# A change to a kernel

A Trainium2 kernel in raw Bass. Each change is traced through the code before it is run; then its result is given, and at the end why.

## The inputs

From the reference program:

~~~python
kernel_name = 'mk_hybrid_d1_jaxref_r8_a42d21'
~~~

The reference program's inputs, by name, type and shape:

~~~text
L0_attn_a_u: float32 [16, 256, 128]
L0_attn_a_W_in: float32 [548, 128]
L0_attn_a_conv_w: float32 [288, 1, 4]
L0_attn_a_conv_b: float32 [288]
L0_attn_a_dt_bias: float32 [4]
L0_attn_a_A_log: float32 [4]
L0_attn_a_D: float32 [4]
L0_attn_a_norm_w: float32 [256]
L0_attn_a_W_out: float32 [128, 256]
L0_attn_b_Win: float32 [512, 128]
L0_attn_b_A_log: float32 [256, 16]
L0_attn_b_WB: float32 [16, 128]
L0_attn_b_WC: float32 [16, 128]
L0_attn_b_Wdt: float32 [256, 128]
L0_attn_b_bdt: float32 [256]
L0_attn_b_dt_bias: float32 [256]
L0_attn_b_gamma: float32 [256]
L0_attn_b_beta: float32 [256]
L0_attn_b_Wout: float32 [128, 256]
L0_ffn_wqkv: float32 [2, 128, 1536]
L0_ffn_q_scale: float32 [2, 64]
L0_ffn_k_scale: float32 [2, 64]
L0_ffn_wo: float32 [2, 512, 128]
L0_ffn_ln_g: float32 [2, 128]
L0_ffn_ln_b: float32 [2, 128]
L0_ffn_w1: float32 [2, 128, 682]
L0_ffn_b1: float32 [2, 682]
L0_ffn_w2: float32 [2, 341, 128]
L0_ffn_b2: float32 [2, 128]
~~~

## The kernel

This version passes the check below. Parts that the changes do not touch are left out, as marked.

~~~python
import numpy as np
import concourse.bass as bass
from concourse import mybir
from contextlib import ExitStack
D, SEQ, BATCH = 128, 256, 16
NT = 2 * SEQ
PAIRS = BATCH // 2
NTOK = BATCH * SEQ
HEADS, DH, WINDOW, DEPTH = 8, 64, 64, 2
INNER = HEADS * DH
HID = 341
HID_TILES = [(0, 128), (128, 128), (256, HID - 256)]
DI = 256
NS = 16
# ... lines 15 to 23 left out
    at, out = 0, {}
# ... lines 25 to 28 left out
FIRST, N_FIRST = layout([
# ... lines 30 to 34 left out
REST, N_REST = layout(
# ... lines 36 to 39 left out
BF, N_BF = layout([("ident16", 128), ("band", 256), ("causal", 384), ("sel", 32 * 128)])
def program(nc, x_in, first_in, rest_in, bf_in, out):
# ... lines 42 to 44 left out
    with ctx:
# ... lines 46 to 49 left out
        X = sb("X", [128, NTOK])
        first = sb("first", [128, N_FIRST])
        rest = sb("rest", [128, N_REST])
        tabs16 = sb("tabs16", [128, N_BF], bf16)
        def F(name, a=0, b=None, p=128):
            at, n = FIRST[name]
            return first[0:p, at + a:at + (n if b is None else b)]
        def W(name, a=0, b=None, p0=0, p=128):
            at, n = REST[name]
            return rest[p0:p, at + a:at + (n if b is None else b)]
# ... lines 60 to 76 left out
        psum = ctx.enter_context(nc.psum_tensor("psum", [128, 8, 512], f32))
        bank = [psum[:, k, :] for k in range(8)]
        STAT = bank[7]
# ... lines 80 to 82 left out
        LRS2 = sb("LRS2", [128, NT])
        CEN2 = sb("CEN2", [128, NT])
        LSQ2 = sb("LSQ2", [128, NT])
# ... lines 86 to 94 left out
        eps_col = sb("eps_col", [128, 1])
        unscale_col = sb("unscale_col", [128, 1])
        a_exp = sb("a_exp", [128, 16])
        sg_bias = sb("sg_bias", [128, 2 * NS])
        th_bias = sb("th_bias", [128, 2 * NS])
        dt_bias_b = sb("dt_bias_b", [128, 2])
        out_bias_b = sb("out_bias_b", [128, 1])
        tab = sb("tab", [128, DEPTH, 2, 4, DH])
        b1f = sb("b1f", [128, DEPTH, 6])
        in_first = sem("in_first")
        in_x = sem("in_x")
        in_rest = sem("in_rest")
        pre_a = sem("pre_a")
        pre_aexp = sem("pre_aexp")
        pre_ps = sem("pre_ps")
        pre_b = sem("pre_b")
        ZS = shared("ssd", [128, 2, NT])
        Y = shared("ssd", [128, 2, NT])
        YS = shared("ssd", [128, 2, NT])
# ... lines 114 to 120 left out
        SEG_BANK, Y_BANK, CB_BANK, X_BANK = (bank[0], bank[1]), (bank[2], bank[3]), bank[4], (bank[6], bank[5])
# ... lines 122 to 124 left out
        XN = shared("ssd", [128, 2, SEQ + CONV - 1])
# ... lines 126 to 137 left out
        a_xt = sem("a_xt")
# ... lines 139 to 147 left out
        a_yd = sem("a_yd")
# ... lines 149 to 151 left out
        a_log = sem("a_log")
# ... lines 153 to 155 left out
        a_x = sem("a_x")
        SLOTS = DEPTH * PAIRS
        R = shared("layers", [128, NTOK])
        QKT = [shared("layers", [128, 8, NT]) for _ in range(2)]
        VT = [shared("layers", [128, 6, INNER]) for _ in range(2)]
        OT = [shared("layers", [128, 4, NT]) for _ in range(2)]
# ... lines 162 to 175 left out
        GE = shared("layers", [128, 3, NT])
        S_BANK, P_BANK, O_BANK = (bank[0], bank[1]), bank[2], bank[0][:, 256:512]
# ... lines 178 to 217 left out
        inner, outer = Norm("fi"), Norm("fo")
# ... lines 219 to 232 left out
        HS = shared("mamba", [128, DEEP, NT])
        CS = shared("mamba", [128, 2, NT])
# ... lines 235 to 240 stand in the diff
        m_rg = sem("m_rg")
        m_ab = sem("m_ab")
# ... lines 243 to 252 left out
        m_zs = sem("m_zs")
# ... lines 254 to 270 left out
        m_g = sem("m_g")
        m_mean = sem("m_mean")
        m_cen = sem("m_cen")
        m_sq = sem("m_sq")
        m_var = sem("m_var")
        m_log = sem("m_log")
        m_rs = sem("m_rs")
        m_n = sem("m_n")
        m_out = sem("m_out")
        m_x = sem("m_x")
# ... lines 281 to 283 left out
        class Slot:
            def __init__(self, eng, ph, i, j, last=None):
                self.eng, self.ph, self.i, self.j = eng, ph, i, j
                last = j if last is None else last
                self.looped = not isinstance(i, int)
                self.post = 1 <= j and last <= SLOTS
                self.pre = -1 <= j and last <= SLOTS - 2
                self.ahead = last + 2 < SLOTS
                self.outer = last + 2 < PAIRS
                self.last = last
            def has(self, m):
                return 0 <= self.j + m and self.last + m < SLOTS
            def side(self, m=0):
                return (self.j + m) % 2
            def layer(self, m):
                assert (self.j + m) // PAIRS == (self.last + m) // PAIRS
                return (self.j + m) // PAIRS
            def tokens(self, m):
                at = (self.j + m) % PAIRS * NT
                return bass.ds(self.i * (2 * NT) + at, NT) if self.looped else slice(at, at + NT)
            def wait_ge(self, semaphore, per, n, slot=0):
                self.count(semaphore, 2 * per, per * (SLOTS * self.ph + self.j + slot) + n)
            def wait_pair(self, semaphore, slot):
                self.count(semaphore, 2, PAIRS * self.ph + (self.j + slot) % PAIRS + 1)
            def count(self, semaphore, per_turn, const):
                if not self.looped:
                    if const > 0:
                        self.eng.wait_ge(semaphore, const)
                else:
                    assert const > 0
                    self.eng.wait_ge(semaphore, self.i * per_turn + const)
            def heads(self, g):
# ... lines 316 to 322 stand in the diff
                    slot(Slot(eng, ph, i, j, j + 2))
            for n in range(6, PAIRS + 1):
                slot(Slot(eng, ph, 0, n))
            with eng.Fori(0, PAIRS // 2 - 2) as i:
                for j in (PAIRS + 1, PAIRS + 2):
                    slot(Slot(eng, ph, i, j, j + PAIRS - 6))
            for n in range(SLOTS - 3, SLOTS + 1):
                slot(Slot(eng, ph, 0, n))
        class Turn:
            def __init__(self, eng, i, j):
                self.eng, self.i, self.j = eng, i, j
                self.looped = not isinstance(i, int)
                self.states = 0 <= j < PAIRS
# ... lines 336 to 341 stand in the diff
                    assert const > 0
                    self.eng.wait_ge(semaphore, self.i * (2 * per) + const)
                elif const > 0:
                    self.eng.wait_ge(semaphore, const)
            def tokens(self, m):
                at = (self.j + m) * NT
                return bass.ds(self.i * (2 * NT) + at, NT) if self.looped else slice(at, at + NT)
        def pairs(eng, turn):
            turn(Turn(eng, 0, -1))
            turn(Turn(eng, 0, 0))
            with eng.Fori(0, PAIRS // 2 - 1) as i:
# ... lines 353 to 366 stand in the diff
            h -= behind + FIRST_ITEM
            m, h = (1, h) if h >= 0 else (0, h + 8 * SPACING)
# ... lines 369 to 371 left out
        def _(sp_):
            sp_.dma_start(first[:, :], first_in).then_inc(in_first, 16)
            sp_.dma_start(X[:, :], x_in).then_inc(in_x, 16)
            sp_.dma_start(tabs16[:, :], bf_in).then_inc(in_first, 16)
            sp_.dma_start(rest[:, :], rest_in).then_inc(in_rest, 16)
# ... lines 377 to 392 left out
        def _(pool):
            pool.wait_ge(in_first, 32)
            def pool_heads(t):
# ... lines 396 to 400 left out
            def decays(t):
                t.wait_ge(a_adt, 1, 1)
                for q in range(8):
                    b, h = divmod(q, SSD_HEADS)
                    t.wait_ge(a_seg, 8, q - 1)
                    a = adt[:, t.j % 2, :].rearrange("p (b t h) -> p b t h", b=2, t=2)[:, b, :, h:h + 1]
                    nc.gpsimd.tensor_tensor(AM[:, q % 2, 0:2, :], F("strict").rearrange("p (t s) -> p t s", t=2),
# ... lines 408 to 414 stand in the diff
            def scaled(k, m, n):
                k.wait_ge(f_rope, 8, n + 1, slot=m)
                k.wait_ge(f_sr, 8, n + 1, slot=m)
                heads = CQ[:, n % 2, :].rearrange("p (h d) -> p h d", d=DH)
                nc.gpsimd.tensor_tensor(heads, heads, SR[:, n % 2, :].unsqueeze(2).to_broadcast([128, HEADS, DH]),
# ... lines 420 to 426 left out
            def square_centred(wait, norm, centred, square):
                wait(norm.cen)
                nc.gpsimd.tensor_tensor(square, centred, centred, ALU.mult).then_inc(norm.sq, 1)
            def pool_slot(k):
# ... lines 431 to 434 left out
                for g in range(8):
# ... lines 436 to 441 left out
                    if k.outer and g == 0:
                        square_centred(outer_at, outer, CEN2[:, :], LSQ2[:, :])
                    if k.post and g == 2:
# ... lines 445 to 451 stand in the diff
                t.wait_ge(m_cs, NS, s + 1)
                t.wait_ge(m_hs, STEPS, k + 1)
# ... lines 454 to 462 left out
            def pool_turn(t):
                for k in range(STEPS):
                    if t.states:
                        if k >= 2:
# ... lines 467 to 472 stand in the diff
                        t.wait_ge(m_ln, 1, 1, pair=1)
                        t.wait_ge(m_lost, 1, 1, pair=1)
                        nc.gpsimd.tensor_tensor(LV[:, :, :], LV[:, :, :], AV[:, :, :], ALU.subtract).then_inc(m_l1p, 1)
                    if k == 18:
                        t.wait_ge(m_l1p, 1, 1, pair=1)
                        t.wait_ge(m_max, 2, 2, pair=1)
                        nc.gpsimd.tensor_tensor(LV[:, :, :], LV[:, :, :], PV[:, :, :], ALU.add).then_inc(m_dt, 1)
# ... lines 480 to 484 left out
                for late in range(2):
                    if t.after:
                        weighted_input(t, late, pair=1)
# ... lines 488 to 494 stand in the diff
            mm = nc.tensor.matmul
            pe.wait_ge(in_first, 32)
# ... lines 497 to 534 left out
            def a_pe_beginning(t, h):
                if h == 2:
                    t.wait_ge(ln_out, 1, 1, pair=1)
                    t.wait_ge(a_xt, 4, 4)
                    for tt in range(4):
                        b, tile = divmod(tt, 2)
                        last = mm(X_BANK[1][:, 4 * tt:4 * tt + 4], XN[:, b, 3 + 128 * tile:131 + 128 * tile],
# ... lines 542 to 555 left out
                elif h in (14, 15):
                    part = h - 14
                    t.wait_ge(a_act, 6, 5 + part, pair=1)
                    for tt in (2 * part, 2 * part + 1):
                        for k in range(2):
                            at = 256 * (tt % 2) + 128 * k
                            last = nc.tensor.transpose(X_BANK[1 - part][:, at:at + 128],
                                                       XA[(t.j + 1) % 2][:, k, 128 * tt:128 * tt + 128], F("ident"))
                    last.then_inc(a_xtp, 1)
            def a_pe_ending(t, h):
                if h in (4, 5):
                    half = h - 4
# ... lines 568 to 581 stand in the diff
                for h in range(16):
                    if t.states and h % 2 == 0:
# ... lines 584 to 590 left out
                    if t.before:
                        a_pe_ending(t, h)
                    if t.after:
# ... lines 594 to 616 stand in the diff
                if j == 0:
                    k.wait_ge(f_qkt, 8, 4 * b + 4, slot=m)
            def scores(k, m, g):
# ... lines 620 to 623 left out
                for tile in range(2):
                    cols = slice(128 * tile, 128 * tile + 128)
                    for window in range(2):
                        at = first_key + 128 * tile + 64 * window
                        seen = first_key + (64 + 64 * window if tile else 0)
                        for s, rows in halves:
                            last = mm(s[64 * window:64 * window + 64, cols], q[rows, at:at + 64], key[rows, seen:seen + 128],
# ... lines 631 to 633 left out
            def flip(k, m, g):
                k.wait_ge(f_rp, 8, g + 1, slot=m)
                k.wait_ge(f_pta, 8, g, slot=m)
                for r in range(2):
                    for tile in range(2):
                        at = 256 * r + 128 * tile
                        last = nc.tensor.transpose(P_BANK[:, at:at + 128],
                                                   P[:, 2 * (g % 2) + r, 128 * tile:128 * tile + 128], F("ident"))
                last.then_inc(f_ptp, 1)
            def weigh(k, m, g, following):
# ... lines 644 to 655 left out
                for r, (o, head, pt) in enumerate(halves):
                    if r and following:
                        wait_scores(k, *following)
                    last = mm(o[:, 192:256], v[:, 2 * b + 1, head], pt[:, 192:256], start=True, stop=True)
                last.then_inc(f_pv, 1)
            def out_projection(k, half):
# ... lines 662 to 666 left out
                for j in (2 * half, 2 * half + 1):
                    last = mm(STAT, W(f"wo{l}", 128 * j, 128 * j + 128), OT[k.side(-1)][:, j, :], start=j == 0, stop=j == 3)
# ... lines 669 to 676 left out
            def hidden(k, half, m, done):
                at, size = HID_TILES[m]
# ... lines 679 to 698 left out
            def down_projection(k, m):
                size = HID_TILES[m][1]
                k.wait_ge(f_ga, 3, max(m, 1) + 1, slot=-1)
                last = mm(STAT, W(f"w2{k.layer(-1)}", 128 * m, 128 * m + 128, p=size), GE[0:size, m, :],
# ... lines 703 to 716 stand in the diff
                    k.wait_ge(f_h, 1, 1, slot=m)
                k.wait_ge(f_prod, 8, n - 1, slot=m)
                mm(QK_BANK[n % 2], HA[k.side(m)][:, 128 * tt:128 * tt + 128],
                   W(f"wqkv{k.layer(m)}", INNER * part, INNER * part + INNER), start=True, stop=True).then_inc(f_pj, 1)
            def project_v(k, tt):
# ... lines 722 to 728 left out
                mm(V_BANK, HA[k.side(1)][:, 128 * tt:128 * tt + 128], W(f"wqkv{k.layer(1)}", 2 * INNER, 3 * INNER),
                   start=True, stop=True).then_inc(f_vp, 1)
            def to_features(k, m, n):
# ... lines 732 to 734 left out
                for c in range(4):
# ... lines 736 to 742 stand in the diff
                    outer_var(k)
# ... lines 744 to 768 left out
            def pe_slot(k):
                for g in range(8):
                    if k.heads(g - 1):
                        if k.heads(g + 1):
                            k.wait_ge(f_nb, 16, 2 * k.heads(g + 1)[1] + 1, slot=k.heads(g + 1)[0])
# ... lines 774 to 779 stand in the diff
                        flip(k, *k.heads(g))
                    for h in range(4 * g, 4 * g + 4):
# ... lines 782 to 787 stand in the diff
                mm(dst, T16("sel", 128 * column, 128 * column + 128, p=96), BS[(t.j + pair) % 2][:, :],
                   start=True, stop=True).then_inc(done, 1)
# ... lines 790 to 793 left out
                spread(t, k // 2, B_BANK[k % 2], m_bb, pair)
# ... lines 795 to 818 stand in the diff
                    mm(SIDE, F("mean128"), X[:, t.tokens(1)], start=True, stop=True).then_inc(ln_mean, 1)
                elif k == 4:
                    pe_wait_ln(t, ln_sq)
                    mm(SIDE, F("mean128"), LSQ[:, :], start=True, stop=True).then_inc(ln_var, 1)
                elif k in (9, 10):
# ... lines 824 to 826 left out
                    else:
                        t.wait_ge(m_log, 1, 1, pair=-1)
# ... lines 829 to 852 left out
            def pe_turn(t):
                if t.states:
                    spread_c(t, 1)
                for k in range(STEPS):
# ... lines 857 to 861 left out
                    if t.before:
# ... lines 863 to 868 stand in the diff
                    spread_b(t, 0, pair=1)
                    spread_c(t, 0, pair=1)
                    spread_b(t, 1, pair=1)
                if t.states:
# ... lines 873 to 879 stand in the diff
            A = nc.scalar.activation
            EXP_LN = "natural_log_exp_and_others"
            nc.scalar.preload_act_table_set(EXP_LN)
# ... lines 883 to 885 left out
            def a_act_ending(t, h):
                if h == 2:
                    for half in range(2):
                        t.wait_ge(a_yg, 2, half + 1, pair=-1)
# ... lines 890 to 896 stand in the diff
                if h == 15:
                    t.wait_ge(ln_var, 1, 1, pair=2)
                    A(LLOG[:, :], STAT, ACT.Ln, bias=eps_col[:, :]).then_inc(ln_log, 1)
                    t.wait_ge(ln_log, 1, 1, pair=2)
                    A(LRS[:, :], LLOG[:, :], ACT.Exp, scale=-0.5).then_inc(ln_rs, 1)
            def a_act_beginning(t, h):
# ... lines 903 to 911 left out
                elif h == 12:
# ... lines 913 to 915 left out
                    for k, dst in enumerate((BA, CA)):
                        t.wait_ge(a_cv, 4, 4, pair=1)
                        rows = slice(32 * k, 32 * k + NS)
                        A(dst[side][:, :], BCT[rows, :, :].rearrange("p b t -> p (b t)"), ACT.Silu,
                          bias=F("a_convb_bc")[rows, :]).then_inc(a_act, 1)
# ... lines 921 to 924 left out
            def a_act_turn(t):
                for h in range(16):
# ... lines 927 to 931 left out
                    if t.before:
                        a_act_ending(t, h)
                    if t.after:
# ... lines 935 to 943 stand in the diff
                A(p[:, 0:128], p[:, 0:128], ACT.Exp, bias=NB[:, s, r, 0:1], scale=-1.0, accum_out=LS[:, s, r, 0:1])
                A(p[:, 128:256], p[:, 128:256], ACT.Exp, bias=NB[:, s, r, 1:2], scale=-1.0,
# ... lines 946 to 950 left out
            def inverse_root(norm, wait, variance, root):
                wait(norm.var)
                A(root, variance, ACT.Ln, bias=eps_col[:, :]).then_inc(norm.log, 1)
                wait(norm.log)
                A(root, root, ACT.Exp, scale=-0.5).then_inc(norm.rs, 1)
            def gelus(k):
                for m, (at, size) in enumerate(HID_TILES):
                    k.wait_ge(f_g, 3, m + 1, slot=-1)
                    A(GE[0:size, m, :], HID_BANK[1][m][0:size, :], ACT.Gelu,
                      bias=b1f[0:size, k.layer(-1), 3 + m:4 + m]).then_inc(f_ge, 1)
# ... lines 961 to 968 left out
            def norms(k, m, n):
                k.wait_ge(f_ss, 8, n + 1, slot=m)
                A(SL[:, n % 2, :], SS[:, n % 2, :], ACT.Ln, scale=SS_SCALE).then_inc(f_sl, 1)
                k.wait_ge(f_sl, 8, n + 1, slot=m)
                A(SR[:, n % 2, :], SL[:, n % 2, :], ACT.Exp, bias=unscale_col[:, :], scale=-0.5).then_inc(f_sr, 1)
            def features(k, m, n):
                tt, part = divmod(n, 2)
# ... lines 976 to 982 stand in the diff
                    k.wait_pair(semaphore, 2)
                if k.outer and h == 5:
                    inverse_root(outer, outer_at, STAT, LSQ2[:, :])
                if k.post and h == 14:
                    inverse_root(inner, inner_at, STAT, LSQ[:, :])
# ... lines 988 to 1007 left out
                        act_dense(k, h)
# ... lines 1009 to 1014 stand in the diff
                if k == 7:
                    for half in range(2):
                        t.wait_ge(m_cen, 2, half + 1, pair=-1)
# ... lines 1018 to 1024 stand in the diff
                if k == 5:
                    t.wait_ge(ln_cen, 1, LN_M + 1, pair=1)
                    A(LSQ[:, :], CEN[:, :], ACT.Square).then_inc(ln_sq, 1)
                elif k == 10:
                    t.wait_ge(ln_var, 1, LN_M + 1, pair=1)
                    A(LLOG[:, :], SIDE, ACT.Ln, bias=eps_col[:, :]).then_inc(ln_log, 1)
# ... lines 1031 to 1071 left out
            def act_turn(t):
                for k in range(STEPS):
                    if t.states:
# ... lines 1075 to 1079 left out
                        A(RG[:, k % DEEP, :], d, ACT.Sigmoid, bias=sg_bias[:, c:c + 1], scale=-1.0).then_inc(m_rg, 1)
# ... lines 1081 to 1086 left out
                    if k == 10:
                        nc.scalar.preload_act_table_set(EXP_LN)
                    if t.before:
# ... lines 1090 to 1101 stand in the diff
            v = nc.vector
            TT, TS, STT = v.tensor_tensor, v.tensor_scalar, v.scalar_tensor_tensor
            v.memset(eps_col[:, :], EPS)
# ... lines 1105 to 1115 left out
            for k in range(2):
                last = TS(F("a_wout", 128 * k, 128 * k + 128), F("a_wout", 128 * k, 128 * k + 128),
# ... lines 1118 to 1121 left out
            def a_dve_ending(t, h):
                if h == 0:
                    t.wait_ge(a_y, 8, 8, pair=-1)
                    for k in range(2):
                        STT(Y[:, k, :], XA[(t.j - 1) % 2][:, k, :], F("a_d", k, k + 1), Y_BANK[k], ALU.mult, ALU.add).then_inc(a_yd, 1)
                elif h == 1:
                    for k in range(2):
                        t.wait_ge(a_yd, 2, k + 1, pair=-1)
                        TT(Y[:, k, :], Y[:, k, :], ZA[(t.j - 1) % 2][:, k, :], ALU.mult).then_inc(a_yg, 1)
                elif h == 7:
                    t.wait_ge(a_rs, 1, 1, pair=-1)
                    for k in range(2):
                        t.wait_ge(a_yg, 2, k + 1, pair=-1)
                        TT(Y[:, k, :], Y[:, k, :], LRS2[:, :], ALU.mult).then_inc(a_yn, 1)
# ... lines 1136 to 1142 stand in the diff
                    t.wait_ge(a_cv, 4, i, pair=1)
                    if i == 0:
                        t.wait_ge(a_act, 6, 4)
                        t.wait_ge(a_z, 5, 3, pair=1)
                        TS(BCT[:, :, :], src, F("a_convc", 3, 4, p=48), None, ALU.mult).then_inc(a_cv, 1)
                    else:
                        STT(BCT[:, :, i:], src[:, :, 0:SEQ - i], F("a_convc", 3 - i, 4 - i, p=48), BCT[:, :, i:],
                            ALU.mult, ALU.add).then_inc(a_cv, 1)
# ... lines 1151 to 1168 left out
            def x_times_dt(t):
                for tt in range(4):
                    t.wait_ge(a_xtp, 2, tt // 2 + 1)
                    at = 256 * (tt % 2)
# ... lines 1173 to 1208 left out
            def a_dve_turn(t):
                for h in range(16):
# ... lines 1211 to 1214 left out
                    if t.states and h % 2 == 0:
# ... lines 1216 to 1221 left out
                        TT(MM[:, q % 4, :], LM[:, q % 2, :], CBM[:, q // 4, :], ALU.mult).then_inc(a_mm, 1)
                    if t.before:
                        a_dve_ending(t, h)
                    if t.after and h:
# ... lines 1226 to 1254 stand in the diff
                   src[64:128, :].rearrange("p (b t) -> p b t", b=2)[:, :, 0:SEQ - 1], 1.0, None, ALU.mult).then_inc(done, 1)
            def maxima(k, m, g, r):
                p, s = P[:, 2 * (g % 2) + r, :], g % 2
                v.tensor_tensor_reduce(p[:, 0:128], S_BANK[r][:, 0:128], T16("band", 0, 128), -1.0, 3e38,
                                       ALU.add, ALU.min, NB[:, s, r, 0:1])
                v.tensor_tensor_reduce(p[:, 128:256], S_BANK[r][:, 128:256], T16("band", 128, 256), -1.0, 3e38,
                                       ALU.add, ALU.min, NB[:, s, r, 1:2]).then_inc(f_nb, 1)
# ... lines 1262 to 1286 left out
            def centre(norm, wait, src, mean, dst):
                wait(norm.mean)
                TT(dst, src, mean, ALU.subtract).then_inc(norm.cen, 1)
            def normalise(norm, wait, centred, root, dst):
                wait(norm.rs)
                wait(norm.cen)
                TT(dst, centred, root, ALU.mult).then_inc(norm.out, 1)
            def gated(k, m):
                size = HID_TILES[m][1]
# ... lines 1296 to 1298 left out
            def after_feed_forward(k):
# ... lines 1300 to 1302 left out
                if k.layer(-1) == DEPTH - 1:
                    k.wait_ge(f_r2, 1, 1, slot=-1)
                    xs = X[:, k.tokens(-1)]
                    TT(xs, xs, r, ALU.add).then_inc(f_x, 1)
            def shift_ahead(k):
                if k.layer(2):
                    k.wait_ge(f_r2, 1, 1, slot=2 - PAIRS)
                else:
                    k.wait_pair(outer.out, 2)
# ... lines 1312 to 1317 stand in the diff
                k.wait_ge(f_xp, 8, n - 1, slot=m)
                x = QK_BANK[part].rearrange("p (h r d) -> p h r d", h=HEADS, r=2)
                t = tab[:, k.layer(m), tt % 2, :, :]
                TT(CQ[:, part, :].rearrange("p (h d) -> p h d", h=HEADS), QK_BANK[part].rearrange("p (h d) -> p h d", h=HEADS),
                   t[:, part, :].unsqueeze(1).to_broadcast([128, HEADS, DH]), ALU.mult)
                clipped(k, m, n)
                y = SQN[:, part, :].rearrange("p (h r d) -> p h r d", h=HEADS, r=2)
                for r in range(2):
                    sin = t[:, 2 + part, 32 * r:32 * r + 32].unsqueeze(1).to_broadcast([128, HEADS, 32])
                    last = TT(y[:, :, r, :], x[:, :, 1 - r, :], sin, ALU.mult)
                last.then_inc(f_prod, 1)
            def sums(k, m, n):
                k.wait_ge(f_sq, 8, n + 1, slot=m)
                k.wait_ge(f_sl, 8, n - 1, slot=m)
                v.reduce_sum(SM[:, n % 2, :], SQN[:, n % 2, :].rearrange("p (h d) -> p h d", d=DH), AX.X).then_inc(f_sm, 1)
# ... lines 1333 to 1339 stand in the diff
                    k.wait_pair(semaphore, 2)
                if k.ahead and h == 19:
                    shift_ahead(k)
                if k.outer and h == 2:
                    centre(outer, outer_at, X[:, k.tokens(2)], STAT, CEN2[:, :])
                if k.outer and h == 7:
# ... lines 1346 to 1363 left out
            def dve_slot(k):
                for g in range(8):
# ... lines 1366 to 1379 left out
                    dve_dense(k, 4 * g + 2)
# ... lines 1381 to 1386 stand in the diff
            dve.wait_ge(m_az, 1)
            def times_b(t, k):
                t.wait_ge(m_bb, STEPS, k + 1)
                t.wait_ge(m_wu, STEPS, k + 1)
                TT(B_BANK[k % 2], WU[:, k % DEEP, :], B_BANK[k % 2], ALU.mult).then_inc(m_vb, 1)
# ... lines 1392 to 1396 left out
            def times_c(t, k):
# ... lines 1398 to 1400 left out
                TT(PC[:, k % DEEP, :], HS[:, k % DEEP, :], C_BANK[k // 2 % 2], ALU.mult).then_inc(m_pce, 1)
            def dve_ending(t, k):
                if k in (0, 1):
                    t.wait_ge(m_acc, STEPS, STEPS - 1 + k, pair=-1)
                    t.wait_ge(m_zs, 2, k + 1, pair=-1)
                    TT(Y[:, k, :], ZM[(t.j - 1) % 2][:, k, :], ACC_BANK[k], ALU.mult).then_inc(m_g, 1)
                elif k in (3, 4):
# ... lines 1408 to 1414 stand in the diff
                    t.wait_ge(m_cen, 2, half + 1, pair=-1)
                    TT(Y[:, half, :], Y[:, half, :], LRS2[:, :], ALU.mult).then_inc(m_n, 1)
# ... lines 1417 to 1423 stand in the diff
                    TT(CEN[:, :], X[:, t.tokens(1)], SIDE, ALU.subtract).then_inc(ln_cen, 1)
                elif k == 9:
# ... lines 1426 to 1429 left out
                    TT(HN[:, :], CEN[:, :], LRS[:, :], ALU.mult).then_inc(ln_out, 1)
# ... lines 1431 to 1457 left out
            def dve_turn(t):
                if t.states:
                    times_b(t, 0)
                for k in range(STEPS):
# ... lines 1462 to 1466 left out
                            times_c(t, k)
                    if t.before:
# ... lines 1469 to 1476 stand in the diff
    one = np.ones((128, 128), np.float32)
    le = (p[:, None] <= p[None, :]).astype(np.float32)
    strict = (p[:, None] > p[None, :]).astype(np.float32)
    half = np.arange(0, DH, 2, dtype=np.float32)
    inv_freq = (1.0 / 10000.0 ** (half / DH)).astype(np.float32)
    t = np.arange(SEQ, dtype=np.float32)
# ... lines 1483 to 1490 left out
    rotary = np.stack(kinds, 1).reshape(2, 128, 4 * DH).transpose(1, 0, 2).reshape(128, 2 * 4 * DH)
# ... lines 1492 to 1509 left out
    for name, (at, n) in sizes.items():
# ... lines 1511 to 1513 left out
def kernel(**inputs):
# ... lines 1515 to 1520 left out
    A = {k[10:]: a for k, a in g.items() if k.startswith("L0_attn_a_")}
# ... lines 1522 to 1525 left out
    f.update({
# ... lines 1527 to 1529 left out
        "a_dtb": np.tile(A["dt_bias"][None, :], (128, 4)), "a_alog": np.tile(A["A_log"][None, :], (128, 4)),
# ... lines 1531 to 1533 left out
        b1 = np.zeros((2, 3 * 128), np.float32)
# ... lines 1535 to 1556 left out
~~~

## The check

Each version is built for the chip and then run in the instruction-level simulator with its race detector on. The run must end, and the outputs must be finite and agree with the reference within bounds. A version can fail by a data race, a semaphore race, a deadlock, NaN or inf, wrong values, a read of memory that it has not written, or a refusal by the build. The simulator fills memory that was never written with NaN and refuses most reads of bytes that still belong to an earlier tile. The race detector takes semaphore waits and drains, with what follows from them, as order. Queue order serves between TensorE's matmuls and transposes, except in the row-tile case below; on another engine it does not order a compute instruction's write after an earlier compute instruction's read, whatever the distance. It also counts as data races, when nothing orders them, two engines on one PSUM bank and 32-partition quadrant, reads included; two matmuls from different row tiles of one tiling mode into one bank and quadrant; and two Pool instructions in which different Q7 cores both read or both write the same 16 partitions, the cores being counted from each operand's start partition. A wait on an engine's compute instruction covers its earlier compute instructions. Most reads of SBUF or PSUM bytes last written under another tensor's name are refused, padding included.

## Change 1, to the kernel above

~~~diff
--- before.py
+++ after.py
@@ -235,6 +235,7 @@
         PC = shared("mamba", [128, DEEP, NT])
         B_BANK, C_BANK, ACC_BANK = (bank[0], bank[2]), (bank[1], bank[3]), (bank[4], bank[5])
         SIDE = bank[6]
+        CLOSE = bank[1]
         STEPS = 2 * NS
         m_bb = sem("m_bb")
         m_bc = sem("m_bc")
@@ -316,7 +317,7 @@
                 m, g = g // 8, g % 8
                 return (m, g) if self.has(m) else None
         def passes(eng, ph, slot):
-            for n in (-2, -1, 0, 1):
+            for n in (-1, 0, 1):
                 slot(Slot(eng, ph, 0, n))
             with eng.Fori(0, 2) as i:
                 for j in (2, 3):
@@ -336,6 +337,8 @@
                 self.before = 1 <= j
                 self.after = -1 <= j < PAIRS - 1
                 self.ahead = j < PAIRS - 2
+                self.final = j == PAIRS - 1
+                self.stat = CLOSE if j == PAIRS else STAT
             def wait_ge(self, semaphore, per, n, pair=0):
                 const = per * (self.j + pair) + n
                 if self.looped:
@@ -353,14 +356,13 @@
                 for j in (1, 2):
                     turn(Turn(eng, i, j))
             turn(Turn(eng, 0, PAIRS - 1))
-            turn(Turn(eng, 0, PAIRS))
         def staged(eng, turn):
             for j in (-2, -1, 0):
                 turn(Turn(eng, 0, j))
             with eng.Fori(0, PAIRS // 2 - 2) as i:
                 for j in (1, 2):
                     turn(Turn(eng, i, j))
-            for j in range(PAIRS - 3, PAIRS + 1):
+            for j in range(PAIRS - 3, PAIRS):
                 turn(Turn(eng, 0, j))
         FIRST_ITEM, SPACING = 2, 4
         def item(k, h, behind):
@@ -408,7 +410,8 @@
                                             a.to_broadcast([128, 2, 128]), ALU.mult)
                     nc.gpsimd.tensor_tensor(AM[:, q % 2, 2, :], F("ones"), a[:, 1, :].to_broadcast([128, 128]),
                                             ALU.mult).then_inc(a_am, 1)
-            staged(pool, pool_heads)
+                    if t.final and q == 3:
+                        square_first(0)
             def rotated(k, m, n):
                 k.wait_ge(f_prod, 8, n + 1, slot=m)
                 nc.gpsimd.tensor_tensor(CQ[:, n % 2, :], CQ[:, n % 2, :], SQN[:, n % 2, :], ALU.add).then_inc(f_rope, 1)
@@ -445,7 +448,11 @@
                         square_centred(inner_at, inner, CEN[:, :], LSQ[:, :])
             def layers_pool(ph):
                 passes(pool, ph, pool_slot)
-            pool.wait_ge(a_x, PAIRS)
+            def square_first(ph):
+                first = Slot(pool, ph, 0, -2)
+                square_centred(lambda semaphore: first.wait_pair(semaphore, 2), outer, CEN2[:, :], LSQ2[:, :])
+            staged(pool, pool_heads)
+            pool.wait_ge(a_yd, 2 * PAIRS)
             layers_pool(0)
             def odd_times_c(t, s):
                 k = 2 * s + 1
@@ -467,6 +474,8 @@
                             weighted_input(t, k)
                         if k % 2 == 0 and k >= 4:
                             odd_times_c(t, k // 2 - 2)
+                    if t.final and k == 5:
+                        square_first(1)
                     if not t.after:
                         continue
                     if k == 16:
@@ -488,7 +497,7 @@
                     if t.states:
                         odd_times_c(t, NS - 2 + late)
             pairs(pool, pool_turn)
-            pool.wait_ge(m_x, PAIRS)
+            pool.wait_ge(m_g, 2 * PAIRS)
             layers_pool(1)
         @block.tensor
         def _(pe):
@@ -568,14 +577,14 @@
                     t.wait_ge(a_ysq, 2, half + 1, pair=-1)
                     if half == 0:
                         t.wait_ge(ln_log, 1, min(1, PAIRS - 1 - t.j), pair=1)
-                    last = mm(STAT, F("mean256"), YS[:, half, :], start=half == 0, stop=half == 1)
+                    last = mm(t.stat, F("mean256"), YS[:, half, :], start=half == 0, stop=half == 1)
                     if half:
                         last.then_inc(a_ms, 1)
                 elif h in (8, 9):
                     half = h - 8
                     t.wait_ge(a_yn, 2, half + 1, pair=-1)
                     t.wait_ge(a_log, 1, 1, pair=-1)
-                    last = mm(STAT, F("a_wout", 128 * half, 128 * half + 128), Y[:, half, :], start=half == 0, stop=half == 1)
+                    last = mm(t.stat, F("a_wout", 128 * half, 128 * half + 128), Y[:, half, :], start=half == 0, stop=half == 1)
                     if half:
                         last.then_inc(a_out, 1)
             def a_pe_turn(t):
@@ -594,23 +603,12 @@
                         a_pe_beginning(t, h)
                     if t.ahead:
                         a_pe_norm(t, h)
+                    if t.final:
+                        a_pe_final(t, h)
                     if t.states and h in (5, 9, 13):
                         heads_out(t, h // 4 - 1)
                 if t.states:
                     heads_out(t, 3)
-            staged(pe, a_pe_turn)
-            pe.wait_ge(in_rest, 16)
-            pe.wait_ge(a_x, PAIRS)
-            for l in range(DEPTH):
-                for g in range(2):
-                    for m, (at, size) in enumerate(HID_TILES):
-                        mm(bank[0][0:size, 8 * l + 3 * g + m:8 * l + 3 * g + m + 1],
-                           W(f"w1{l}", HID * g + at, HID * g + at + size), W(f"lb{l}"), start=True, stop=True)
-            for k in range(2):
-                last = mm(bank[0][:, 16:17], W("b_wout", 128 * k, 128 * k + 128), W("b_beta", k, k + 1),
-                          start=k == 0, stop=k == 1)
-            last.then_inc(pre_ps, 1)
-            pe.wait_ge(pre_b, 1)
             def wait_scores(k, m, g):
                 b, j = divmod(g, 4)
                 k.wait_ge(f_nb, 16, 2 * g, slot=m)
@@ -703,14 +701,14 @@
                           start=m == 0, stop=m == 2)
                 if m == 2:
                     last.then_inc(f_ff, 1)
-            def outer_mean(k):
+            def outer_mean(k, stat=STAT):
                 if k.j > -2:
                     k.wait_pair(outer.log, 1)
                 k.wait_ge(f_r2, 1, 1, slot=-2)
-                mm(STAT, F("mean128"), X[:, k.tokens(2)], start=True, stop=True).then_inc(outer.mean, 1)
-            def outer_var(k):
+                mm(stat, F("mean128"), X[:, k.tokens(2)], start=True, stop=True).then_inc(outer.mean, 1)
+            def outer_var(k, stat=STAT):
                 k.wait_pair(outer.sq, 2)
-                mm(STAT, F("mean128"), LSQ2[:, :], start=True, stop=True).then_inc(outer.var, 1)
+                mm(stat, F("mean128"), LSQ2[:, :], start=True, stop=True).then_inc(outer.var, 1)
             def project(k, m, n):
                 tt, part = divmod(n, 2)
                 if n == 0:
@@ -736,7 +734,39 @@
                     last = nc.tensor.transpose(T_BANK[:, 128 * c:128 * c + 128],
                                                CQ[:, part, 128 * c:128 * c + 128], F("ident"))
                 last.then_inc(f_xp, 1)
+            def small_sums(l):
+                for g in range(2):
+                    for m, (at, size) in enumerate(HID_TILES):
+                        mm(X_BANK[1][0:size, 8 * l + 3 * g + m:8 * l + 3 * g + m + 1],
+                           W(f"w1{l}", HID * g + at, HID * g + at + size), W(f"lb{l}"), start=True, stop=True)
+            def a_pe_final(t, h):
+                first = Slot(pe, 0, 0, -2)
+                if h == 2:
+                    t.wait_ge(a_xt, 4, 4)
+                    pe.wait_ge(a_x, 1)
+                    outer_mean(first, X_BANK[0])
+                elif h in (6, 10):
+                    pe.wait_ge(in_rest, 16)
+                    small_sums((h - 6) // 4)
+                elif h == 8:
+                    outer_var(first, X_BANK[0])
+                elif h == 11:
+                    for k in range(2):
+                        last = mm(X_BANK[1][:, 16:17], W("b_wout", 128 * k, 128 * k + 128), W("b_beta", k, k + 1),
+                                  start=k == 0, stop=k == 1)
+                    last.then_inc(pre_ps, 1)
+            def pe_closing(k, h):
+                if k.ph:
+                    at = {3: 1, 4: 2, 8: 5, 9: 6, 15: 13, 16: 14}
+                    if h in at:
+                        pe_ending(Turn(pe, 0, PAIRS), at[h])
+                else:
+                    at = {5: 4, 6: 5, 13: 8, 14: 9}
+                    if h in at:
+                        a_pe_ending(Turn(pe, 0, PAIRS), at[h])
             def pe_dense(k, h):
+                if k.j == -1:
+                    pe_closing(k, h)
                 if k.outer and h == 1:
                     outer_mean(k)
                 if k.outer and h == 4:
@@ -774,6 +804,8 @@
                         weigh(k, *k.heads(g - 1), k.heads(g + 2))
                     elif k.heads(g + 2):
                         wait_scores(k, *k.heads(g + 2))
+                    if k.j == -1 and g == 6:
+                        pe.wait_ge(m_x if k.ph else a_x, PAIRS)
                     if k.heads(g + 2):
                         scores(k, *k.heads(g + 2))
                     if k.heads(g):
@@ -782,6 +814,9 @@
                         pe_dense(k, h)
             def layers_pe(ph):
                 passes(pe, ph, pe_slot)
+            staged(pe, a_pe_turn)
+            pe.wait_ge(a_yd, 2 * PAIRS)
+            pe.wait_ge(pre_b, 1)
             layers_pe(0)
             pe.wait_ge(f_x, PAIRS)
             def spread(t, column, dst, done, pair):
@@ -795,24 +830,24 @@
             def spread_c(t, s, pair=0):
                 t.wait_ge(m_pce, NS, s - 1, pair=pair)
                 spread(t, NS + s, C_BANK[s % 2], m_bc, pair)
-            def half_sum(k, weight, source, done):
-                last = mm(STAT, weight(k), source[:, k, :], start=k == 0, stop=k == 1)
+            def half_sum(stat, k, weight, source, done):
+                last = mm(stat, weight(k), source[:, k, :], start=k == 0, stop=k == 1)
                 if k:
                     last.then_inc(done, 1)
             def pe_ending(t, k):
                 if k in (1, 2):
                     t.wait_ge(m_g, 2, k, pair=-1)
-                    half_sum(k - 1, lambda half: F("mean256"), Y, m_mean)
+                    half_sum(t.stat, k - 1, lambda half: F("mean256"), Y, m_mean)
                 elif k in (5, 6):
                     t.wait_ge(m_sq, 2, k - 4, pair=-1)
                     t.wait_ge(m_cen, 2, 2, pair=-1)
-                    half_sum(k - 5, lambda half: F("mean256"), YS, m_var)
+                    half_sum(t.stat, k - 5, lambda half: F("mean256"), YS, m_var)
                 elif k in (13, 14):
                     t.wait_ge(m_n, 2, k - 12, pair=-1)
                     if t.after and k == 13:
                         t.wait_ge(m_abs, 2, 2, pair=1)
                         t.wait_ge(m_max, 2, 2, pair=1)
-                    half_sum(k - 13, lambda half: W("b_wout", 128 * half, 128 * half + 128), Y, m_out)
+                    half_sum(t.stat, k - 13, lambda half: W("b_wout", 128 * half, 128 * half + 128), Y, m_out)
             def pe_beginning(t, k):
                 if k == 1:
                     t.wait_ge(m_zs, 2, 2)
@@ -863,6 +898,11 @@
                         pe_ending(t, k)
                     if t.after:
                         pe_beginning(t, k)
+                    if t.final and k == 1:
+                        t.wait_ge(m_zs, 2, 2)
+                        outer_mean(Slot(pe, 1, 0, -2), SIDE)
+                    if t.final and k == 7:
+                        outer_var(Slot(pe, 1, 0, -2), SIDE)
                     if t.states and 2 <= k < STEPS - 1:
                         accumulate(t, k - 2)
                 if t.after:
@@ -873,7 +913,7 @@
                     for k in range(STEPS - 3, STEPS):
                         accumulate(t, k)
             pairs(pe, pe_turn)
-            pe.wait_ge(m_x, PAIRS)
+            pe.wait_ge(m_g, 2 * PAIRS)
             layers_pe(1)
         @block.scalar
         def _(act):
@@ -890,7 +930,7 @@
                         A(YS[:, half, :], Y[:, half, :], ACT.Square).then_inc(a_ysq, 1)
                 elif h == 6:
                     t.wait_ge(a_ms, 1, 1, pair=-1)
-                    A(LRS2[:, :], STAT, ACT.Ln, bias=eps_col[:, :]).then_inc(a_log, 1)
+                    A(LRS2[:, :], t.stat, ACT.Ln, bias=eps_col[:, :]).then_inc(a_log, 1)
                     t.wait_ge(a_log, 1, 1, pair=-1)
                     A(LRS2[:, :], LRS2[:, :], ACT.Exp, scale=-0.5).then_inc(a_rs, 1)
             def a_act_norm(t, h):
@@ -935,9 +975,8 @@
                         a_act_beginning(t, h)
                     if t.ahead:
                         a_act_norm(t, h)
-            nc.scalar.preload_act_table_set(EXP_LN)
-            staged(act, a_act_turn)
-            act.wait_ge(pre_b, 1)
+                    if t.final and h == 10:
+                        root_first(0, X_BANK[0])
             def exponentials(k, m, g, r):
                 p, s = P[:, 2 * (g % 2) + r, :], g % 2
                 k.wait_ge(f_nb, 16, 2 * g + r + 1, slot=m)
@@ -976,7 +1015,21 @@
                 k.wait_ge(f_xp, 8, n + 1, slot=m)
                 A(QKT[k.side(m)][:, 4 * part:4 * part + 4, 128 * tt:128 * tt + 128],
                   T_BANK.rearrange("p (c t) -> p c t", t=128), ACT.Copy).then_inc(f_qkt, 1)
+            def root_first(ph, variance):
+                first = Slot(act, ph, 0, -2)
+                inverse_root(outer, lambda semaphore: first.wait_pair(semaphore, 2), variance, LSQ2[:, :])
+            def act_closing(k, h):
+                if k.ph:
+                    at = {5: 7, 9: 10}
+                    if h in at:
+                        act_ending(Turn(act, 0, PAIRS), at[h])
+                else:
+                    at = {0: 2, 8: 6}
+                    if h in at:
+                        a_act_ending(Turn(act, 0, PAIRS), at[h])
             def act_dense(k, h):
+                if k.j == -1:
+                    act_closing(k, h)
                 def inner_at(semaphore):
                     k.wait_ge(semaphore, 1, 1, slot=-1)
                 def outer_at(semaphore):
@@ -1009,6 +1062,10 @@
             def layers_act(ph):
                 nc.scalar.preload_act_table_set(EXP_LN)
                 passes(act, ph, act_slot)
+            nc.scalar.preload_act_table_set(EXP_LN)
+            staged(act, a_act_turn)
+            act.wait_ge(a_yd, 2 * PAIRS)
+            act.wait_ge(pre_b, 1)
             layers_act(0)
             SIG_TANH = "sigmoid_and_others"
             def act_ending(t, k):
@@ -1018,7 +1075,7 @@
                         A(YS[:, half, :], Y[:, half, :], ACT.Square).then_inc(m_sq, 1)
                 elif k == 10:
                     t.wait_ge(m_var, 1, 1, pair=-1)
-                    A(LRS2[:, :], STAT, ACT.Ln, bias=eps_col[:, :]).then_inc(m_log, 1)
+                    A(LRS2[:, :], t.stat, ACT.Ln, bias=eps_col[:, :]).then_inc(m_log, 1)
                     t.wait_ge(m_log, 1, 1, pair=-1)
                     A(LRS2[:, :], LRS2[:, :], ACT.Exp, scale=-0.5).then_inc(m_rs, 1)
             def act_beginning(t, k):
@@ -1090,12 +1147,14 @@
                         act_ending(t, k)
                     if t.after:
                         act_beginning(t, k)
+                    if t.final and k == 10:
+                        root_first(1, SIDE)
                     if k == 10:
                         nc.scalar.preload_act_table_set(SIG_TANH)
                 if t.states:
                     copy_c(t, NS - 1)
             pairs(act, act_turn)
-            nc.scalar.preload_act_table_set(EXP_LN)
+            act.wait_ge(m_g, 2 * PAIRS)
             layers_act(1)
         @block.vector
         def _(dve):
@@ -1136,7 +1195,7 @@
                 elif h == 10:
                     xs = X[:, t.tokens(-1)]
                     t.wait_ge(a_out, 1, 1, pair=-1)
-                    TT(xs, xs, STAT, ALU.add).then_inc(a_x, 1)
+                    TT(xs, xs, t.stat, ALU.add).then_inc(a_x, 1)
             def conv_bc(t, taps):
                 src = pair(X_BANK[0][0:48, :])
                 for i in taps:
@@ -1226,29 +1285,8 @@
                         a_dve_beginning(t, h)
                     if t.ahead:
                         a_dve_norm(t, h)
-            staged(dve, a_dve_turn)
-            dve.wait_ge(a_x, PAIRS)
-            dve.wait_ge(in_rest, 16)
-            dve.wait_ge(pre_ps, 1)
-            for l in range(DEPTH):
-                for g in range(2):
-                    for m, (at, size) in enumerate(HID_TILES):
-                        c = 3 * g + m
-                        TT(b1f[0:size, l, c:c + 1], bank[0][0:size, 8 * l + c:8 * l + c + 1],
-                           W(f"b1{l}", c, c + 1, p=size), ALU.add)
-                TS(W(f"w1{l}"), W(f"w1{l}"), W(f"lg{l}"), None, ALU.mult)
-                for t in range(2):
-                    TT(tab[:, l, t, :, :].rearrange("p a d -> p (a d)"), W("rotary", 4 * DH * t, 4 * DH * t + 4 * DH),
-                       W(f"qks{l}"), ALU.mult)
-            v.tensor_copy(out_bias_b[:, :], bank[0][:, 16:17])
-            for k in range(2):
-                TS(W("b_wout", 128 * k, 128 * k + 128), W("b_wout", 128 * k, 128 * k + 128), W("b_gamma", k, k + 1),
-                   None, ALU.mult)
-            TT(dt_bias_b[:, :], W("b_bdt"), W("b_dtb"), ALU.add)
-            TS(sg_bias[:, :], W("b_alog"), -1.0, float(np.log(2.0)), ALU.mult, ALU.add)
-            TS(th_bias[:, :], W("b_alog"), -0.5, float(0.5 * np.log(2.0)), ALU.mult, ALU.add).then_inc(pre_b, 1)
-            dve.wait_ge(pre_b, 1)
-            dve.wait_ge(a_x, PAIRS)
+                    if t.final:
+                        a_dve_final(t, h)
             def shifted(src, dst, done):
                 TS(dst[0:64, :], src[0:64, :], 1.0, None, ALU.mult)
                 TS(dst[64:128, :].rearrange("p (b t) -> p b t", b=2)[:, :, 1:],
@@ -1312,6 +1350,51 @@
                 k.wait_ge(f_pj, 8, 8)
                 k.wait_ge(f_vp, 4, 4)
                 shifted(R[:, k.tokens(2)], HA[k.side(2)], f_h)
+            def centre_first(ph, mean):
+                first = Slot(dve, ph, 0, -2)
+                centre(outer, lambda semaphore: first.wait_pair(semaphore, 2), X[:, first.tokens(2)], mean, CEN2[:, :])
+            def normalise_first(ph):
+                first = Slot(dve, ph, 0, -2)
+                normalise(outer, lambda semaphore: first.wait_pair(semaphore, 2), CEN2[:, :], LSQ2[:, :],
+                          R[:, first.tokens(2)])
+                shift_ahead(first)
+            def layer_weights(l):
+                for g in range(2):
+                    for m, (at, size) in enumerate(HID_TILES):
+                        c = 3 * g + m
+                        TT(b1f[0:size, l, c:c + 1], X_BANK[1][0:size, 8 * l + c:8 * l + c + 1],
+                           W(f"b1{l}", c, c + 1, p=size), ALU.add)
+                TS(W(f"w1{l}"), W(f"w1{l}"), W(f"lg{l}"), None, ALU.mult)
+            def layer_tables(l):
+                for t in range(2):
+                    TT(tab[:, l, t, :, :].rearrange("p a d -> p (a d)"), W("rotary", 4 * DH * t, 4 * DH * t + 4 * DH),
+                       W(f"qks{l}"), ALU.mult)
+            def scan_weights():
+                v.tensor_copy(out_bias_b[:, :], X_BANK[1][:, 16:17])
+                for k in range(2):
+                    TS(W("b_wout", 128 * k, 128 * k + 128), W("b_wout", 128 * k, 128 * k + 128), W("b_gamma", k, k + 1),
+                       None, ALU.mult)
+            def scan_biases():
+                TT(dt_bias_b[:, :], W("b_bdt"), W("b_dtb"), ALU.add)
+                TS(sg_bias[:, :], W("b_alog"), -1.0, float(np.log(2.0)), ALU.mult, ALU.add)
+                TS(th_bias[:, :], W("b_alog"), -0.5, float(0.5 * np.log(2.0)), ALU.mult, ALU.add).then_inc(pre_b, 1)
+            def a_dve_final(t, h):
+                if h == 3:
+                    dve.wait_ge(in_rest, 16)
+                    layer_tables(0)
+                elif h == 4:
+                    centre_first(0, X_BANK[0])
+                elif h == 5:
+                    layer_tables(1)
+                elif h == 12:
+                    normalise_first(0)
+                elif h == 13:
+                    dve.wait_ge(pre_ps, 1)
+                    layer_weights(0)
+                elif h == 15:
+                    layer_weights(1)
+                    scan_weights()
+                    scan_biases()
             def products(k, m, n):
                 tt, part = divmod(n, 2)
                 k.wait_ge(f_sq, 8, n + 1, slot=m)
@@ -1333,7 +1416,18 @@
             def clipped(k, m, n):
                 k.wait_ge(f_sm, 8, n + 1, slot=m)
                 TS(SS[:, n % 2, :], SM[:, n % 2, :], SS_CLIP, None, ALU.max).then_inc(f_ss, 1)
+            def dve_closing(k, h):
+                if k.ph:
+                    at = {4: (3, 4), 12: (9, 10), 18: (16,)}
+                    for step in at.get(h, ()):
+                        dve_ending(Turn(dve, 0, PAIRS), step)
+                else:
+                    at = {10: (7,), 16: (10,)}
+                    for step in at.get(h, ()):
+                        a_dve_ending(Turn(dve, 0, PAIRS), step)
             def dve_dense(k, h):
+                if k.j == -1:
+                    dve_closing(k, h)
                 def inner_at(semaphore):
                     k.wait_ge(semaphore, 1, 1, slot=-1)
                 def outer_at(semaphore):
@@ -1381,6 +1475,11 @@
                     dve_dense(k, 4 * g + 3)
             def layers_dve(ph):
                 passes(dve, ph, dve_slot)
+            staged(dve, a_dve_turn)
+            for h in (0, 1):
+                a_dve_ending(Turn(dve, 0, PAIRS), h)
+            dve.wait_ge(a_yd, 2 * PAIRS)
+            dve.wait_ge(pre_b, 1)
             layers_dve(0)
             dve.wait_ge(f_x, PAIRS)
             v.memset(AB[:, :, :].rearrange("p k (b t) -> p (k b) t", b=2)[:, :, 0:1], 0.0).then_inc(m_az, 1)
@@ -1408,7 +1507,7 @@
                     half = k - 3
                     t.wait_ge(m_mean, 1, 1, pair=-1)
                     t.wait_ge(m_g, 2, half + 1, pair=-1)
-                    TT(Y[:, half, :], Y[:, half, :], STAT, ALU.subtract).then_inc(m_cen, 1)
+                    TT(Y[:, half, :], Y[:, half, :], t.stat, ALU.subtract).then_inc(m_cen, 1)
                 elif k in (9, 10):
                     half = k - 9
                     t.wait_ge(m_rs, 1, 1, pair=-1)
@@ -1417,7 +1516,7 @@
                 elif k == 16:
                     xs = X[:, t.tokens(-1)]
                     t.wait_ge(m_out, 1, 1, pair=-1)
-                    STT(xs, STAT, out_bias_b[:, :], xs, ALU.add, ALU.add).then_inc(m_x, 1)
+                    STT(xs, t.stat, out_bias_b[:, :], xs, ALU.add, ALU.add).then_inc(m_x, 1)
             def dve_beginning(t, k):
                 if k == 3:
                     t.wait_ge(ln_mean, 1, LN_M + 1, pair=1)
@@ -1469,8 +1568,14 @@
                         dve_ending(t, k)
                     if t.after:
                         dve_beginning(t, k)
+                    if t.final and k == 3:
+                        centre_first(1, SIDE)
+                    if t.final and k == 13:
+                        normalise_first(1)
             pairs(dve, dve_turn)
-            dve.wait_ge(m_x, PAIRS)
+            for k in (0, 1):
+                dve_ending(Turn(dve, 0, PAIRS), k)
+            dve.wait_ge(m_g, 2 * PAIRS)
             layers_dve(1)
 def shape_tables():
     p = np.arange(128)
~~~

### Trace

1. The diff in order.
 - `CLOSE = bank[1]`. `passes` drops slot -2. `Turn` gains `final` and `stat`. `pairs` and `staged` drop turn 8.
 - Pool: `square_first` runs in both final turns, and `a_yd` or `m_g` at 16 replaces `a_x` or `m_x` at 8.
 - PE: endings use `t.stat`. Small sums move from bank 0 to `X_BANK[1]` (bank 5). The first outer mean and variance use bank 6. `pe_closing` runs in slot -1, and there is a wait at g == 6.
 - ACT: `root_first`, `act_closing`, and one preload removed.
 - DVE: first centre and normalise, the weight preparation spread over h, `dve_closing`, and endings 0 and 1 issued before the layers.

2. Is any work of slot -2 lost? At j = -2, `post` and `pre` are false, `outer` and `ahead` are true, and items give only m = 0 or 1, for which `has` fails. What remains is mean, centre, square, variance, root, normalise and `shift_ahead`. Each has a `_first` form or a direct call. `wait_pair(…, 2)` gives 8·ph + 0 + 1, so 1 and 9, the old values. The `f_r2` wait is 16·ph - 3: none in phase 0, 13 in phase 1.

3. Is any work of turn 8 lost? Phase A endings have DVE h 0, 1, 7, 10, ACT 2, 6 and PE 4, 5, 8, 9. The closings hold all of them but DVE h 0 and 1, which DVE issues before the layers. Mamba has DVE 0, 1, 3, 4, 9, 10, 16, ACT 7, 10 and PE 1, 2, 5, 6, 13, 14, all present. `tokens(-1)` at j = 8 is 3584:4096, in bounds.

4. Can slot -1 of phase 0 deadlock? DVE issues h 0 and 1 first, so `a_yd` reaches 16 and `a_yg` 16. ACT h = 0 squares; PE h = 5, 6 sums; ACT h = 8 takes the root; DVE h = 10 multiplies; PE h = 13, 14 projects; DVE h = 16 adds. The `ln_log` wait has n = min(1, -1) = -1, so 8 + 1 - 1 = 8, the total that exists. PE's `a_x` wait of 8 at g == 6 follows its h = 16 at g = 4. The chain runs forward.

5. Phase 1: PE h 3, 4; DVE 4; ACT 5; PE 8, 9; ACT 9; DVE 12; PE 15, 16; DVE 18. At ACT h = 5 the closing comes before the outer root, and its `m_cen` comes from DVE h = 4, after DVE's outer centre at h = 2. No backward edge appears.

6. Bank 1 holds the closing statistics. Is it still in use? It is `SEG_BANK[1]` in phase A. PE waits `a_yd` 16, and DVE's last `a_yd` follows `a_y`, which needs every decay product. In mamba it is `C_BANK[0]`, and `m_g` 16 follows `m_acc` for all steps. Scores first exist at g + 2 = 8 in slot -1, after the new wait. Inside the closing, the variance matmul waits `m_cen` 2, and the projection waits `m_n` or `a_yn`, which follow the root. Closed on these lines. The numbers of the QK, V and T banks are left out.

7. STAT is written by `outer_mean` of slot -1 at h = 1. Its last ending reader is DVE's `a_x` of pair 6, earlier on DVE than the `a_yd` 16 that PE waits for. A wait on an engine's compute instruction covers its earlier compute instructions. The same holds for `m_x` under `m_g`.

8. Bank 6 in the final A turn: PE h = 2 waits `a_xt` 4·7 + 4 = 32, so the transposed x has been read. DVE centres at h = 4, Pool squares at q = 3, PE writes the variance at h = 8 after `outer.sq`, and ACT reads it at h = 10. PE's later `pre_b` covers ACT's read, because DVE's `normalise_first` waited `outer.rs`. Can Pool block the heads? Pool has already signalled AM for q = 3, and DVE h = 4 needs only early heads.

9. Bank 5: the small sums follow the same `a_xt` wait. The matmuls use disjoint columns, each with start. The Trainium skill says a first matmul clears bits over the bank, not data, so finished columns survive. The two-step column 16 group at h = 11 has nothing between its halves. DVE reads and rescales `w1` and `b_wout` after `pre_ps`. Both engines wait `in_rest` before reading `rest`. DVE and ACT then wait `pre_b` before using `tab` and `b1f`.

10. SIDE in the final mamba turn: the mean at k = 1 waits `m_zs` 2·7 + 2 = 16, the wait that a normal beginning makes. The variance waits `outer.sq`, and Pool's square at k = 5 needs DVE k = 3. ACT's root at k = 10 sits between the EXP_LN and SIG_TANH preloads. The preload removed before `layers_act(1)` repeats the one inside `layers_act`.

11. X: pair 0 at `outer_mean` is covered by `a_x` 1 in phase A and by later DVE work that PE consumed in mamba. Pair 1 in slot -1 is covered by `a_yd` or `m_g`. Pair 7 is read at slot 5, after the g == 6 wait; DVE's own read there waits on PE's mean, which gives the order.

12. Statistics buffers: Pool rewrites LSQ2 after `outer.cen` reaches 2, which covers DVE's first normalise. DVE rewrites CEN2 after `outer.rs`, behind Pool's square. ACT rewrites LRS2 after `a_yd` or `m_g` at 16, which covers DVE's previous product.

13. Aliasing: R is in "layers", Y and YS in "ssd". If both groups start at one base, ZS has 4 KiB per partition, as much as R for pairs 0 and 1, the only R parts written through slot -1. Y would be met by R pair 2 in slot 0, after DVE waited `a_out` or `m_out`. HS is live in the final mamba turn. Y and YS serve mamba as well, so "mamba" must lie clear of them. The body of `shared` and the place of HA are left out, so this stays unproven but shows no printed conflict.

14. Names: `act_ending`, `pe_ending` and `dve_ending` are defined after the phase 0 layers, but the closings call them only when `k.ph` is 1. `square_first`, `root_first` and `a_dve_final` are defined before the moved `staged` calls.

15. The counts, banks and buffers traced all close. The riskiest new access is the early write of `R[:, 0:512]` over memory shared with the scan; the buffer sizes support it, and `normalise_first` waits `outer.rs`. Second is bank 1 as CLOSE, closed by the wait for `a_x` or `m_x` of 8 before the first scores. The forecast is a pass, with the unseen layout as the remaining doubt.

Verdict before the run: it passes the check (chance of passing: 77 in 100).

### Result

The version passed the check. It also gave the right result on a Trainium2 chip.

## Why change 1 passed

A near version deadlocked:

~~~text
DeadlockException: Deadlock detected!
simulate(): machine quiescent with 12 timeline(s) still parked — deadlock:
  Core 0: PE waits for PL, PL waits for PE.
  The program has branches, so an instruction said to be still to come may never run.
  Core 0: PE is stuck at I-3858 (Matmult, kernel.py:710): fo_sq (Sem187) is 0 and must be >= 1. PL I-514 (TensorTensor, kernel.py:430) would add 1, but comes 2 instructions after I-511, where PL is stuck; 11 more instructions would add to it.
[cut]
~~~

From that version to this one:

~~~diff
--- before.py
+++ after.py
@@ -411,4 +411,6 @@
                     nc.gpsimd.tensor_tensor(AM[:, q % 2, 2, :], F("ones"), a[:, 1, :].to_broadcast([128, 128]),
                                             ALU.mult).then_inc(a_am, 1)
+                    if t.final and q == 3:
+                        square_first(0)
             def rotated(k, m, n):
                 k.wait_ge(f_prod, 8, n + 1, slot=m)
@@ -451,5 +453,4 @@
                 square_centred(lambda semaphore: first.wait_pair(semaphore, 2), outer, CEN2[:, :], LSQ2[:, :])
             staged(pool, pool_heads)
-            square_first(0)
             pool.wait_ge(a_yd, 2 * PAIRS)
             layers_pool(0)
@@ -748,5 +749,5 @@
                     pe.wait_ge(in_rest, 16)
                     small_sums((h - 6) // 4)
-                elif h == 7:
+                elif h == 8:
                     outer_var(first, X_BANK[0])
                 elif h == 11:
~~~

The easiest place to break was the first variance sum of phase 0. `outer_var(first, X_BANK[0])` stands inside PE's final turn, ahead of PE's later heads, and it waits for Pool's square. Pool's `decays` in turn wait for PE through `t.wait_ge(a_seg, 8, q - 1)`: 56 + q - 1 in turn 7, so 58 at q = 3 and 62 at q = 7.

The near version put `square_first(0)` after `staged(pool, pool_heads)`, behind q = 7. The message shows PE at the variance `Matmult`, with `fo_sq` 0 and 1 needed. The square, I-514, comes 2 instructions after I-511, where Pool is stuck. That fits q = 7's first product, likely waiting for `a_seg` 62 from heads PE would issue after the variance sum; the message does not name that semaphore.

Here `if t.final and q == 3:` places the square right after q = 3's AM signal. It needs only `outer.cen`, which DVE gives at h = 4 from the mean PE issued at h = 2. So no later head stands between Pool and the square. The variance also moved from h = 7 to `elif h == 8:`. The rule is queue order plus semaphore waits, from code and message.

The trace in hindsight. The forecast was right. Step 8 decided it: it asked whether Pool and the heads could block each other, and named the q = 3 placement and DVE h = 4. It did not count `a_seg`, 58 against 62, and "needs only early heads" rested on left-out PE and DVE lines.
Step 4 is loose in "follows its h = 16 at g = 4": PE's last phase 0 closing item is h = 14, at g = 3; h = 16 is DVE's. The conclusion stands.
Steps 6 and 13 rested on left-out bank names and the body of `shared`, and step 11's mamba order on unnamed DVE work. The pass settles these for the checker, and the chip run gave the right result.

To carry over. When work for the next phase is placed inside another engine's per-head loop, count which head each engine has reached at both ends of the new wait, and check that the producer does not stand behind a wait for heads the consumer issues later.
